# Cross-attention followed by three quantised LoRA feed-forward blocks with residuals

A Trainium2 kernel in raw Bass, and a series of changes to it. Each change is traced through the code, then its result is given.

The kernel cuts 8192 tokens into 16 chunks of 512 and runs five engine queues inside one `nc.Block()`. In the attention phase, written as `chunk`, each chunk is normalised and projected, the query and key projections are split into fp16 high and low parts that travel through DRAM into `q_stack` and `k_stack`, and the scores are shifted by their maximum, exponentiated and normalised before the value and output projections add into `x_all`. Weights are transposed, dequantised and merged with their LoRA terms before and during the first chunks, through PSUM banks that the attention uses later. The feed-forward phase, written as `step`, pipelines three blocks of two layers over the chunks and stores the result. All order between engines and DMAs comes from explicit semaphores.

## The inputs

The reference program's inputs, by name, type and shape:

~~~text
x: float32 [128, 64, 128]
ctx_1024: float32 [128, 64, 128]
L0_xattn_Wk_w: float32 [128, 128]
L0_xattn_Wk_b: float32 [128]
L0_xattn_Wq_w: float32 [128, 128]
L0_xattn_Wq_b: float32 [128]
L0_xattn_Wv_w: float32 [128, 128]
L0_xattn_Wv_b: float32 [128]
L0_xattn_Wo_w: float32 [128, 128]
L0_xattn_Wo_b: float32 [128]
L0_ffn_qweights: int32 [6, 128, 128]
L0_ffn_scales: float32 [6, 128, 8]
L0_ffn_biases: float32 [6, 128]
L0_ffn_lora_a: float32 [6, 32, 128]
L0_ffn_lora_b: float32 [6, 128, 32]
L0_ffn_ln_gamma: float32 [3, 128]
L0_ffn_ln_beta: float32 [3, 128]
~~~

## The kernel

This version passes the check below. Parts that the changes do not touch are left out, as marked.

~~~python
from contextlib import ExitStack
import concourse.bass as bass
from concourse import mybir
F32 = mybir.dt.float32
F16 = mybir.dt.float16
BF16 = mybir.dt.bfloat16
I32 = mybir.dt.int32
ALU = mybir.AluOpType
ACT = mybir.ActivationFunctionType
AX_X = mybir.AxisListType.X
BATCH, SEQ, D = 128, 64, 128
HEADS = 16
DH = D // HEADS
TOKENS = BATCH * SEQ
P = 128
TILE = P
CHUNK = 512
TPC = CHUNK // TILE
NCHUNK = TOKENS // CHUNK
PPC = CHUNK // (2 * SEQ)
GROUPS = 4
SLOTS = HEADS // GROUPS
ROWS_PER_SLOT = DH * 2 * 2
GROUP = 16
NSC = D // GROUP
RANK = 32
NLIN = 6
NBLK = 3
EPS = 1e-5
SCALE = 1.0 / (DH ** 0.5)
STACK_DMAS = SLOTS + 2
ROW_BQ, ROW_BK, ROW_BV, ROW_BO = 0, 1, 2, 3
ROW_BL = 4
ROW_GAMMA = ROW_BL + NLIN
ROW_BETA = ROW_GAMMA + NBLK
NROWS = ROW_BETA + NBLK
BIAS_ROWS = [ROW_BV, ROW_BO, ROW_BL, ROW_BL + 2, ROW_BL + 4]
STAGES = 8
EARLY = {13: (0,), 14: (1, 2), 16: (3, 4)}
FIRST_STEP = 5
def build(nc, x, ctx_in, wk, bk, wq, bq, wv, bv, wo, bo, qw, qs, qb, la, lb, gamma, beta, out):
    x_t = x.rearrange("b s d -> (b s) d").rearrange("(c t p) d -> c p t d", t=TPC, p=P)
    ctx_t = ctx_in.rearrange("b s d -> (b s) d").rearrange("(c t p) d -> c p t d", t=TPC, p=P)
    out_t = out.rearrange("b s d -> (b s) d").rearrange("(c t p) d -> c p t d", t=TPC, p=P)
    x_pt = x.rearrange("b s d -> (b s) d").rearrange("(c t p) d -> p c t d", t=TPC, p=P)
    q_dram = nc.dram_tensor("q_parts", [NCHUNK, P, 2, 2 * CHUNK], F16, kind="Internal").ap()
    k_dram = nc.dram_tensor("k_parts", [NCHUNK, P, 2, CHUNK], F16, kind="Internal").ap()
    with ExitStack() as es:
        def sb(name, shape, dt=F32):
            return es.enter_context(nc.sbuf_tensor(name, shape, dt))
        def ps(name, shape, dt=F32):
            return es.enter_context(nc.psum_tensor(name, shape, dt))
        def sem(name):
            return es.enter_context(nc.semaphore(name))
        ident = sb("ident", [P, P])
        ident_bf = sb("ident_bf", [P, P], BF16)
        neg_ident = sb("neg_ident", [P, P], F16)
        minus_half = sb("minus_half", [P, 2 * TPC])
        w_in = {k: sb("w_in_" + k, [P, P]) for k in "qkvo"}
        rows = sb("rows", [NROWS, P])
        rows_h = sb("rows_h", [NROWS, P])
        qw_in = sb("qw_in", [P, NLIN, P], I32)
        qs_in = sb("qs_in", [P, NLIN, NSC])
        la_in = [sb("la_in0", [P, P]), sb("la_in1", [2 * RANK, P])]
        lb_in = sb("lb_in", [P, NLIN, RANK])
        w_t = {k: sb("w_t_" + k, [P, P]) for k in "qkv"}
        wo_split = sb("wo_split", [P, 2, 2, P])
        wo_t = sb("wo_t", [P, 2, 2, P])
        cols = sb("cols", [P, NROWS])
        cols_h = sb("cols_h", [P, NROWS])
        row_mid = sb("row_mid", [NROWS, P], BF16)
        row_r1 = sb("row_r1", [NROWS, P])
# ... lines 73 to 111 left out
        att_ps = ps("att_ps", [P, CHUNK])
        wo_ps = ps("wo_ps", [P, CHUNK])
        work0 = ps("work0", [P, CHUNK])
        work1 = ps("work1", [P, CHUNK])
        bank = [score_ps[0][:, 0:CHUNK], score_ps[0][:, CHUNK:], score_ps[1][:, 0:CHUNK], score_ps[1][:, CHUNK:],
                att_ps[:, :], wo_ps[:, :], work0[:, :], work1[:, :]]
        s_qk_load = sem("s_qk_load")
# ... lines 119 to 124 left out
        s_split = sem("s_split")
        s_tr = sem("s_tr")
        s_wready = sem("s_wready")
        s_pick = sem("s_pick")
        s_deq = sem("s_deq")
        s_lbt_ps = sem("s_lbt_ps")
        s_lbt = sem("s_lbt")
        s_lora = sem("s_lora")
        s_weff = sem("s_weff")
        s_lint_ps = sem("s_lint_ps")
        s_lint = sem("s_lint")
        s_xin = [sem(f"s_xin{i}") for i in range(3)]
        s_xnext = [sem(f"s_xnext{i}") for i in range(2)]
        s_ctxin = [sem(f"s_ctxin{i}") for i in range(2)]
        s_aggr = sem("s_aggr")
        s_bn = sem("s_bn")
        s_stats = sem("s_stats")
        s_rstd = sem("s_rstd")
        s_nmr = sem("s_nmr")
        s_xln = sem("s_xln")
        s_xln_ps = sem("s_xln_ps")
        s_xln_t = sem("s_xln_t")
# ... lines 147 to 150 left out
        s_q_rest, s_k_rest = sem("s_q_rest"), sem("s_k_rest")
        s_q_lo, s_k_lo = sem("s_q_lo"), sem("s_k_lo")
        s_q_out, s_k_out = sem("s_q_out"), sem("s_k_out")
        s_stack = [sem(f"s_stack{i}") for i in range(2)]
        s_v_ps = sem("s_v_ps")
        s_v = sem("s_v")
# ... lines 157 to 178 left out
        def live(c):
            return not isinstance(c, int) or 0 <= c < NCHUNK
        def some(count):
            return not isinstance(count, int) or count > 0
        def query0(pair, b):
            return 256 * (pair // 2) + SEQ * (pair % 2) + TILE * b
        def chunks(eng, body, step):
            for c in range(-3, 2):
                body(c, c % 2, c // 2)
            with eng.Fori(1, 6) as i:
                body(2 * i, 0, i)
                body(2 * i + 1, 1, i)
            for c in range(12, NCHUNK + 2):
                body(c, c % 2, c // 2)
                for t in EARLY.get(c, ()):
                    step(t, t % 2)
        def steps(eng, body):
            for t in range(FIRST_STEP, 8):
                body(t, t % 2)
            with eng.Fori(4, 8) as i:
                body(2 * i, 0)
                body(2 * i + 1, 1)
            for t in range(16, NCHUNK + STAGES - 1):
                body(t, t % 2)
        def first_layer_bank(v, t):
            return bank[6] if isinstance(t, int) and t == 2 else bank[3 - v]
        def transpose_bank(v, t):
            return bank[3] if isinstance(t, int) and t < FIRST_STEP else (None, bank[5], bank[4], bank[3])[v]
        def second_layer_bank(v, t):
            return bank[6] if isinstance(t, int) and t < FIRST_STEP else (None, bank[4], bank[3], bank[6])[v]
        block = es.enter_context(nc.Block())
        @block.sync
        def _(sp):
            sp.dma_start(x_all[:, 0, :, :], x_t[0]).then_inc(s_xin[0], 16)
            for k, src in (("q", wq), ("k", wk)):
                sp.dma_start(w_in[k][:, :], src).then_inc(s_qk_load, 16)
            sp.dma_start(ctx_sb[0][:, :, :], ctx_t[0]).then_inc(s_ctxin[0], 16)
            for r, src in ((ROW_BQ, bq), (ROW_BK, bk), (ROW_BV, bv), (ROW_BO, bo)):
                sp.dma_start(rows[r:r + 1, :], src.rearrange("(a n) -> a n", a=1)).then_inc(s_row_load, 16)
            sp.dma_start(rows[ROW_BL:ROW_BL + NLIN, :], qb).then_inc(s_row_load, 16)
            sp.dma_start(rows[ROW_GAMMA:ROW_GAMMA + NBLK, :], gamma).then_inc(s_row_load, 16)
            sp.dma_start(rows[ROW_BETA:ROW_BETA + NBLK, :], beta).then_inc(s_row_load, 16)
            sp.dma_start(x_all[:, 1, :, :], x_t[1]).then_inc(s_xin[1], 16)
            for k, src in (("v", wv), ("o", wo)):
                sp.dma_start(w_in[k][:, :], src).then_inc(s_vo_load, 16)
            def chunk(c, par, half):
                if isinstance(c, int) and c == -2:
                    sp.dma_start(x_all[:, 2:4, :, :], x_pt[:, 2:4, :, :]).then_inc(s_xin[2], 16)
                    sp.dma_start(qw_in[:, :, :], qw.rearrange("l o d -> o l d")).then_inc(s_fload, 16)
                    sp.dma_start(qs_in[:, :, :], qs.rearrange("l o s -> o l s")).then_inc(s_fload, 16)
                    la_rows = la.rearrange("l r d -> (l r) d")
                    sp.dma_start(la_in[0][:, :], la_rows[0:P, :]).then_inc(s_fload, 16)
                    sp.dma_start(la_in[1][:, :], la_rows[P:, :]).then_inc(s_fload, 16)
                    sp.dma_start(lb_in[:, :, :], lb.rearrange("l o r -> o l r")).then_inc(s_fload, 16)
                if live(c + 2):
                    sp.wait_ge(s_q_lo, c + 3)
                    sp.dma_start(q_dram[c + 2], parts[par][:, 0, :, :].rearrange("f l t -> f (l t)").unsqueeze(1)
                                 .broadcast_to([P, 2, 2 * CHUNK])).then_inc(s_q_out, 16)
                if live(c + 4):
                    if live(c + 2):
                        sp.wait_ge(s_ctx_ps, c + 3)
                    sp.dma_start(ctx_sb[par][:, :, :], ctx_t[c + 4]).then_inc(s_ctxin[par], 16)
                    if not isinstance(c, int) or c >= 0:
                        sp.dma_start(x_all[:, c + 4, :, :], x_t[c + 4]).then_inc(s_xnext[par], 16)
                if live(c + 2):
                    if live(c):
                        sp.wait_ge(s_scores, PPC * (c + 1))
                    sp.wait_ge(s_k_lo, c + 3)
                    sp.dma_start(k_dram[c + 2], parts[par][:, 1, :, :]).then_inc(s_k_out, 16)
                    if isinstance(c, int) and c < 0:
                        sp.wait_ge(s_const, c + 8)
                    sp.wait_ge(s_q_out, 16 * (c + 3))
                    src = q_dram[c + 2].rearrange("(g s j) a (l t) -> s (j a l) g t", g=GROUPS, s=SLOTS, l=2)
                    for s in range(SLOTS):
                        r = ROWS_PER_SLOT * s
                        sp.dma_start(q_stack[par][r:r + ROWS_PER_SLOT, :, s, :], src[s]).then_inc(s_stack[par], 16)
                    sp.wait_ge(s_k_out, 16 * (c + 3))
                    src = k_dram[c + 2].rearrange("(g r) l t -> (r l) g t", g=GROUPS)
                    for a in range(2):
                        sp.dma_start(k_stack[par][a:P:2, :, :], src).then_inc(s_stack[par], 16)
            def step(t, par):
                k = t - 7
                if live(k):
                    sp.wait_ge(p_out, k + 1)
                    sp.dma_start(out_t[k], x_all[:, k, :, :]).then_inc(s_store, 16)
            chunks(sp, chunk, step)
            steps(sp, step)
            sp.wait_ge(s_store, 16 * NCHUNK)
        @block.gpsimd
        def _(pool):
# ... lines 269 to 273 left out
            pool.wait_ge(s_const, 3)
            def chunk(c, par, half):
                if isinstance(c, int) and c == -2:
                    nc.gpsimd.memset(bias3[:, :], 0.0).then_inc(s_const, 1)
                    nc.gpsimd.memset(wo_split[:, :, :, :], 0.0).then_inc(s_const, 1)
                    nc.gpsimd.memset(q_stack[0][:, :, :, :].bitcast(F32), 0.0).then_inc(s_const, 1)
                if isinstance(c, int) and c == -1:
                    nc.gpsimd.memset(q_stack[1][:, :, :, :].bitcast(F32), 0.0).then_inc(s_const, 1)
                    for i in range(2):
                        nc.gpsimd.memset(v_diag[i][:, :], 0.0).then_inc(s_const, 1)
                for p in range(PPC):
                    n = PPC * c + p
                    mc = c - (p == 0)
                    if live(mc):
                        m = n - 1
                        pool.wait_ge(s_rz, m + 1)
                        e = probs[(p - 1) % 4]
                        nc.gpsimd.tensor_tensor(e[:, :, :], e[:, :, :],
                                                rz[(p - 1) % 4][:, :].unsqueeze(1).broadcast_to([P, HEADS, SEQ]),
                                                ALU.mult).then_inc(s_probs, 1)
                    if p == 1 and live(c + 3):
                        pool.wait_ge(s_stats, c + 4)
                        if some(c + 3):
                            pool.wait_ge(s_xln, c + 3)
                        nc.gpsimd.tensor_tensor(rstd[:, :], veps[:, :], minus_half[:, 0:TPC], ALU.pow).then_inc(s_rstd, 1)
                        pool.wait_ge(s_rstd, c + 4)
                        nc.gpsimd.tensor_tensor(nmr[:, :], negmean[:, :], rstd[:, :], ALU.mult).then_inc(s_nmr, 1)
# ... lines 301 to 307 left out
            def step(t, par):
                if live(t) or live(t - 6):
                    if live(t - 7):
                        pool.wait_ge(p_z[3], t - 6)
                    norm_scales(0, 0 if live(t) else TPC, 2 * TPC if live(t - 6) else TPC, t + 1)
                if live(t - 4) or live(t - 2):
                    if live(t - 5):
                        pool.wait_ge(p_z[2], t - 4)
                    if live(t - 3):
                        pool.wait_ge(p_z[1], t - 2)
                    norm_scales(1, 0 if live(t - 4) else TPC, 2 * TPC if live(t - 2) else TPC, t - 1)
                if live(t):
                    if some(t - 1):
                        pool.wait_ge(p_zt[0], t - 1)
                    nc.gpsimd.tensor_tensor(z[0][par][:, :, :], x_all[:, t, :, :],
                                            rs2[0][:, 0:TPC].unsqueeze(2).broadcast_to([P, TPC, D]),
                                            ALU.mult).then_inc(p_z0, 1)
                    pool.wait_ge(p_nmr[0], t + 1)
                    pool.wait_ge(p_z0, t + 1)
                    nc.gpsimd.tensor_tensor(z[0][par][:, :, :], z[0][par][:, :, :],
                                            nmr2[0][:, 0:TPC].unsqueeze(2).broadcast_to([P, TPC, D]),
                                            ALU.add).then_inc(p_z[0], 1)
# ... lines 330 to 332 left out
        def _(dve):
            dve.wait_ge(s_const, 2)
            nc.vector.tensor_copy(ident_bf[:, :], ident[:, :]).then_inc(s_cast, 1)
            nc.vector.tensor_scalar(neg_ident[:, :], ident[:, :], -1.0, None, ALU.mult).then_inc(s_cast, 1)
            def small_weights():
                nc.vector.tensor_tensor(pick_a[:, :], ident[:, 0:NROWS], ident[:, 32:32 + NROWS], ALU.add).then_inc(s_pick, 1)
                dve.wait_ge(s_pick, 1)
                nc.vector.tensor_tensor(pick[:, :], pick_a[:, :], ident[:, 64:64 + NROWS], ALU.add).then_inc(s_pick, 1)
                dve.wait_ge(s_pick, 2)
                for i, r in enumerate(BIAS_ROWS):
                    nc.vector.tensor_copy(pick_row[:, i, :], pick[:, r:r + 1].broadcast_to([P, P])).then_inc(s_pick, 1)
                dve.wait_ge(s_row_load, 16 * 7)
                nc.vector.tensor_copy(rows_h[:, :].rearrange("p (h j) -> p h j", j=DH),
                                      rows[:, :].rearrange("p (j h) -> p h j", j=DH)).then_inc(s_wperm, 1)
                dve.wait_ge(s_const, 5)
                nc.vector.tensor_copy(bias3[0:NROWS, :], rows[:, :]).then_inc(s_split, 1)
                dve.wait_ge(s_split, 1)
                nc.vector.tensor_tensor(row_r1[:, :], rows[:, :], bias3[0:NROWS, :], ALU.subtract).then_inc(s_split, 1)
                dve.wait_ge(s_split, 2)
                nc.vector.tensor_copy(bias3[32:32 + NROWS, :], row_r1[:, :]).then_inc(s_split, 1)
                nc.vector.tensor_copy(row_mid[:, :], row_r1[:, :]).then_inc(s_split, 1)
                dve.wait_ge(s_split, 4)
                nc.vector.tensor_tensor(row_r2[:, :], row_r1[:, :], row_mid[:, :],
                                        ALU.subtract).then_inc(s_split, 1)
                dve.wait_ge(s_split, 5)
                nc.vector.tensor_copy(bias3[64:64 + NROWS, :], row_r2[:, :]).then_inc(s_split, 1)
                dve.wait_ge(s_vo_load, 16 * 2)
                wo_cols = w_in["o"][:, :].rearrange("p (j o u) -> p o u j", o=2, u=8)
                for o in range(2):
                    for b in range(2):
                        dst = wo_split[:, o, b, :].rearrange("p (u b j) -> p b u j", u=8, b=2)
                        nc.vector.tensor_copy(dst[:, b], wo_cols[:, o]).then_inc(s_wperm, 1)
            def feed_forward_weights():
                dve.wait_ge(s_fload, 16 * 5)
                nc.vector.tensor_scalar(w_deq[:, :, :], qw_in[:, :, :], 1.0 / 7.5, -1.0, ALU.mult,
                                        ALU.add).then_inc(s_deq, 1)
                dve.wait_ge(s_deq, 1)
                nc.vector.tensor_tensor(
                    w_deq[:, :, :].rearrange("p l (s e) -> p (l s) e", e=GROUP),
                    w_deq[:, :, :].rearrange("p l (s e) -> p (l s) e", e=GROUP),
                    qs_in[:, :, :].rearrange("p l s -> p (l s)").unsqueeze(2).broadcast_to([P, NLIN * NSC, GROUP]),
                    ALU.mult).then_inc(s_deq, 1)
                dve.wait_ge(s_lbt_ps, 2)
                nc.vector.tensor_copy(lb_t[0][:, :], bank[4][:, 0:P]).then_inc(s_lbt, 1)
                nc.vector.tensor_copy(lb_t[1][:, :], bank[5][0:2 * RANK, 0:P]).then_inc(s_lbt, 1)
                dve.wait_ge(s_deq, 2)
                for i in range(NLIN):
                    dve.wait_ge(s_lora, i + 1)
                    nc.vector.tensor_tensor(w_eff[:, i, :], bank[i % 4][:, 0:P] if i < 4 else bank[i][:, 0:P],
                                            w_deq[:, i, :], ALU.add).then_inc(s_weff, 1)
            def combine(k, bn_done, step_done, used, done, st, ag, ve, nm):
                dve.wait_ge(bn_done, k + 1)
                nc.vector.tensor_tensor(ag[:, 0, :], st[:, :, 1], st[:, :, 4], ALU.add)
                nc.vector.scalar_tensor_tensor(ag[:, 1, :], st[:, :, 2], EPS * D, st[:, :, 5], ALU.add, ALU.add)
                nc.vector.tensor_tensor(ag[:, 2, :], st[:, :, 1], st[:, :, 4], ALU.subtract).then_inc(step_done, 1)
                dve.wait_ge(step_done, 2 * k + 1)
                nc.vector.scalar_tensor_tensor(ag[:, 3, :], ag[:, 2, :], 0.25, ag[:, 2, :], ALU.mult,
                                               ALU.mult).then_inc(step_done, 1)
                dve.wait_ge(step_done, 2 * k + 2)
                if some(k):
                    dve.wait_ge(used, k)
                nc.vector.tensor_scalar(nm[:, :], ag[:, 0, :], -0.5, None, ALU.mult)
                nc.vector.scalar_tensor_tensor(ve[:, :], ag[:, 1, :], 1.0 / D, ag[:, 3, :], ALU.mult,
                                               ALU.add).then_inc(done, 1)
            def chunk(c, par, half):
                if isinstance(c, int) and c == -2:
                    small_weights()
                for p in range(PPC):
                    n = PPC * c + p
                    if isinstance(c, int) and c == -1 and p == 3:
                        feed_forward_weights()
                    if live(c):
                        dve.wait_ge(s_scores, n + 1)
                        if some(n - 1):
                            dve.wait_ge(s_shifted, n - 1)
                        nc.vector.tensor_reduce(negmax[p % 2][:, :],
                                                score_ps[p % 2][:, :].rearrange("p (h k) -> p k h", k=SEQ),
                                                AX_X, ALU.max, negate=True).then_inc(s_negmax, 1)
                    if p == 1 and live(c + 3):
                        if isinstance(c, int) and c + 3 < 3:
                            dve.wait_ge(s_xin[c + 3], 16)
                        elif not isinstance(c, int) or c + 3 >= 4:
                            dve.wait_ge(s_xnext[1 - par], 16 * (half + par))
                        for t in range(TPC):
                            ins = nc.vector.bn_stats(stats[:, t, :], x_all[:, c + 3, t, :])
                        ins.then_inc(s_bn, 1)
                        combine(c + 3, s_bn, s_aggr, s_nmr, s_stats, stats, agg, veps, negmean)
                    mc = c - (p == 0)
                    if live(mc):
                        m = n - 1
                        q = (p - 1) % 2
                        dve.wait_ge(s_exp, m + 1)
                        nc.vector.tensor_reduce(zsum[q][:, :], probs[(p - 1) % 4][:, :, :].rearrange("p h k -> p k h"),
                                                AX_X, ALU.add).then_inc(s_zsum, 1)
                        dve.wait_ge(s_zsum, m + 1)
                        if some(m - 3):
                            dve.wait_ge(s_probs, m - 3)
                        nc.vector.reciprocal(rz[(p - 1) % 4][:, :], zsum[q][:, :]).then_inc(s_rz, 1)
                    if p == 3 and live(c - 2):
                        dve.wait_ge(s_wo, c - 1)
                        nc.vector.tensor_tensor(x_all[:, c - 2, :, :],
                                                wo_ps[:, :].rearrange("p (t d) -> p t d", t=TPC),
                                                x_all[:, c - 2, :, :], ALU.add).then_inc(s_x2, 1)
            def batch_stats(b, lo, hi, count):
                combine(count - 1, p_bn[b], p_mv[b], p_nmr[b], p_st[b], st2[b][:, lo:hi, :], ag2[b][:, :, lo:hi],
                        ve2[b][:, lo:hi], nm2[b][:, lo:hi])
            def step(t, par):
                if isinstance(t, int) and t <= FIRST_STEP:
                    dve.wait_ge(s_x2, t + 1 if t < FIRST_STEP else NCHUNK)
                if live(t):
                    for i in range(TPC):
                        ins = nc.vector.bn_stats(st2[0][:, i, :], x_all[:, t, i, :])
                if live(t - 6):
                    dve.wait_ge(p_y[3], t - 5)
                    for i in range(TPC):
                        ins = nc.vector.bn_stats(st2[0][:, TPC + i, :], bank[0][:, TILE * i:TILE * (i + 1)])
                if live(t) or live(t - 6):
                    ins.then_inc(p_bn[0], 1)
                    batch_stats(0, 0 if live(t) else TPC, 2 * TPC if live(t - 6) else TPC, t + 1)
                if live(t - 4):
                    dve.wait_ge(p_y[2], t - 3)
                    for i in range(TPC):
                        ins = nc.vector.bn_stats(st2[1][:, i, :], bank[1][:, TILE * i:TILE * (i + 1)])
                if live(t - 2):
                    dve.wait_ge(p_y[1], t - 1)
                    for i in range(TPC):
                        ins = nc.vector.bn_stats(st2[1][:, TPC + i, :], first_layer_bank(1, t)[:, TILE * i:TILE * (i + 1)])
                if live(t - 4) or live(t - 2):
                    ins.then_inc(p_bn[1], 1)
                    batch_stats(1, 0 if live(t - 4) else TPC, 2 * TPC if live(t - 2) else TPC, t - 1)
                for v, k in ((3, t - 7), (2, t - 5), (1, t - 3)):
                    if live(k):
                        q = (par - 2 * v - 1) % 2
                        dve.wait_ge(p_c[v], k + 1)
                        if v == 3:
                            if some(k):
                                dve.wait_ge(p_ht, k)
                        elif some(k - 1):
                            dve.wait_ge(p_h[v + 1], k - 1)
                        nc.vector.scalar_tensor_tensor(h[v][0 if v == 3 else q][:, :], second_layer_bank(v, t),
                                                       cols[:, ROW_BL + 2 * v - 1:ROW_BL + 2 * v],
                                                       h[v - 1][q][:, :], ALU.add, ALU.add).then_inc(p_h[v], 1)
                if live(t - 7):
                    k = t - 7
                    dve.wait_ge(p_ht, k + 1)
                    nc.vector.tensor_tensor(x_all[:, k, :, :], bank[5].rearrange("p (t d) -> p t d", t=TPC),
                                            x_all[:, k, :, :], ALU.add).then_inc(p_out, 1)
            chunks(dve, chunk, step)
            steps(dve, step)
        @block.scalar
        def _(act):
            def transposed(i):
                act.wait_ge(s_tr, (1, 2, 4)[i])
                nc.scalar.activation(w_t["qkv"[i]][:, :].rearrange("p (h j) -> p h j", j=DH),
                                     bank[i][:, 0:P].rearrange("p (j h) -> p h j", j=DH), ACT.Copy).then_inc(s_wready, 1)
            transposed(0)
            transposed(1)
            def feed_forward_weights():
                for i in range(NLIN):
                    act.wait_ge(s_lint_ps, i + 1)
                    nc.scalar.activation(lin_t[:, i, :], bank[i][:, 0:P] if i < 4 else bank[i % 4][:, P:2 * P],
                                         ACT.Copy).then_inc(s_lint, 1)
            def chunk(c, par, half):
                if isinstance(c, int) and c == -2:
                    act.wait_ge(s_tr, 3)
                    nc.scalar.activation(cols[:, :], bank[3][:, 0:NROWS], ACT.Copy).then_inc(s_wready, 1)
                    nc.scalar.activation(cols_h[:, :], bank[3][:, NROWS:2 * NROWS], ACT.Copy).then_inc(s_wready, 1)
                if isinstance(c, int) and c == -1:
                    transposed(2)
                    act.wait_ge(s_tr, 5)
                    nc.scalar.activation(wo_t[:, :, :, :].rearrange("p o b n -> p (o b n)"), bank[4],
                                         ACT.Copy).then_inc(s_wready, 1)
                def exponentials(p):
                    n = PPC * c + p
                    act.wait_ge(s_shifted, n + 1)
                    if some(n - 3):
                        act.wait_ge(s_pv, n - 3)
                    nc.scalar.activation(probs[p][:, :, :].rearrange("p h k -> p (h k)"), score_ps[p % 2][:, :],
                                         ACT.Exp, scale=SCALE).then_inc(s_exp, 1)
                if live(c):
                    exponentials(0)
                if live(c + 2):
                    act.wait_ge(s_ctx_ps, c + 3)
                    if some(c + 1):
                        act.wait_ge(s_v_ps, c + 1)
                    nc.scalar.activation(ctx_tr[par][:, :], work1[:, :], ACT.Copy).then_inc(s_ctx_t, 1)
                    act.wait_ge(s_xln_ps, c + 3)
                    if some(c + 2):
                        act.wait_ge(s_q_ps, c + 2)
                    nc.scalar.activation(xln_t[:, :], work0[:, :], ACT.Copy).then_inc(s_xln_t, 1)
                if live(c):
                    exponentials(1)
                if live(c + 2):
                    act.wait_ge(s_q_ps, c + 3)
                    if some(c + 1):
                        act.wait_ge(s_q_out, 16 * (c + 1))
                    if isinstance(c, int) and c == -2:
                        act.wait_ge(s_wready, 4)
                    nc.scalar.activation(parts[par][:, 0, 0, :], work0[:, :], ACT.Identity,
                                         bias=cols_h[:, ROW_BQ:ROW_BQ + 1]).then_inc(s_q_hi, 1)
                    act.wait_ge(s_q_rest, c + 3)
                    nc.scalar.activation(parts[par][:, 0, 1, :], work0[:, :], ACT.Identity,
                                         bias=cols_h[:, ROW_BQ:ROW_BQ + 1]).then_inc(s_q_lo, 1)
                if live(c - 1):
                    act.wait_ge(s_pv, PPC * c)
                    if some(c - 2):
                        act.wait_ge(s_wo, c - 2)
                    nc.scalar.activation(att_t[1 - par][:, :, :].rearrange("p o t -> p (o t)"), att_ps[:, :],
                                         ACT.Copy).then_inc(s_att_t, 1)
                if live(c):
                    exponentials(2)
                if live(c + 2):
                    act.wait_ge(s_k_ps, c + 3)
                    if some(c + 1):
                        act.wait_ge(s_k_out, 16 * (c + 1))
                    nc.scalar.activation(parts[par][:, 1, 0, :], work1[:, :], ACT.Identity,
                                         bias=cols_h[:, ROW_BK:ROW_BK + 1]).then_inc(s_k_hi, 1)
                    act.wait_ge(s_k_rest, c + 3)
                    nc.scalar.activation(parts[par][:, 1, 1, :], work1[:, :], ACT.Identity,
                                         bias=cols_h[:, ROW_BK:ROW_BK + 1]).then_inc(s_k_lo, 1)
                if isinstance(c, int) and c == -1:
                    feed_forward_weights()
                if live(c):
                    exponentials(3)
                if live(c + 1):
                    act.wait_ge(s_v_ps, c + 2)
                    if live(c - 1):
                        act.wait_ge(s_pv, PPC * c)
                    elif isinstance(c, int) and c == -1:
                        act.wait_ge(s_const, 9)
                    for b in range(2):
                        dst = v_diag[1 - par][SEQ * b:SEQ * (b + 1), :].rearrange("p (u a e) -> p u a e", a=4, e=16)
                        ins = nc.scalar.activation(
                            dst[:, :, 0:4:3, DH * b:DH * (b + 1)],
                            work0[SEQ * b:SEQ * (b + 1), :].rearrange("p (u s j) -> p u s j", s=2, j=DH), ACT.Copy)
                    ins.then_inc(s_v, 1)
                if live(c + 3):
# ... lines 570 to 572 left out
                    for t in range(TPC):
                        ins = nc.scalar.activation(xln[:, t, :], x_all[:, c + 3, t, :], ACT.Identity,
                                                   bias=nmr[:, t:t + 1], scale=rstd[:, t:t + 1])
                    ins.then_inc(s_xln, 1)
            def normalise(v, k, b, lo, count, src):
                act.wait_ge(p_nmr[b], count)
                if some(k):
# ... lines 580 to 584 left out
            def step(t, par):
                for v, k in ((3, t - 7), (2, t - 5), (1, t - 3)):
                    if live(k):
                        act.wait_ge(p_zt[v], k + 1)
                        if some(k):
                            act.wait_ge(p_c[v], k)
                        nc.scalar.activation(g[v - 1][:, :], transpose_bank(v, t), ACT.Gelu,
                                             bias=cols[:, ROW_BETA + v - 1:ROW_BETA + v],
                                             scale=cols[:, ROW_GAMMA + v - 1:ROW_GAMMA + v]).then_inc(p_g[v], 1)
                if live(t - 6):
                    normalise(3, t - 6, 0, TPC, t + 1, bank[0])
                if live(t - 4):
                    normalise(2, t - 4, 1, 0, t - 1, bank[1])
                if live(t - 2):
                    normalise(1, t - 2, 1, TPC, t - 1, first_layer_bank(1, t))
                if live(t - 1):
                    k = t - 1
                    act.wait_ge(p_zt[0], k + 1)
                    if some(k - 1):
                        act.wait_ge(p_h[1], k - 1)
                    nc.scalar.activation(h[0][(par - 1) % 2][:, :], bank[7], ACT.Copy).then_inc(p_h[0], 1)
            chunks(act, chunk, step)
            steps(act, step)
        @block.tensor
        def _(pe):
            pe.wait_ge(s_const, 2)
            pe.wait_ge(s_qk_load, 16 * 2)
            for i, k in enumerate("qk"):
                nc.tensor.transpose(bank[i][:, 0:P], w_in[k][:, :], ident[:, :]).then_inc(s_tr, 1)
            pe.wait_ge(s_wperm, 1)
            nc.tensor.transpose(bank[3][:, 0:NROWS], rows[:, :], ident[0:NROWS, 0:NROWS])
            nc.tensor.transpose(bank[3][:, NROWS:2 * NROWS], rows_h[:, :],
                                ident[0:NROWS, 0:NROWS]).then_inc(s_tr, 1)
            pe.wait_ge(s_wready, 2)
            pe.wait_ge(s_cast, 2)
            def value_and_output_weights():
                pe.wait_ge(s_vo_load, 16 * 2)
                nc.tensor.transpose(bank[2][:, 0:P], w_in["v"][:, :], ident[:, :]).then_inc(s_tr, 1)
                pe.wait_ge(s_wperm, 5)
                for o in range(2):
                    for b in range(2):
                        ins = nc.tensor.transpose(bank[4][:, P * (2 * o + b):P * (2 * o + b + 1)],
                                                  wo_split[:, o, b, :], ident[:, :])
                ins.then_inc(s_tr, 1)
            def feed_forward_weights():
                pe.wait_ge(s_fload, 16 * 5)
                pe.wait_ge(s_wready, 6)
                pe.wait_ge(s_pick, 2 + len(BIAS_ROWS))
                pe.wait_ge(s_split, 6)
                lb_cols = lb_in[:, :, :].rearrange("p l r -> p (l r)")
                nc.tensor.transpose(bank[4][:, 0:P], lb_cols[:, 0:P], ident[:, :]).then_inc(s_lbt_ps, 1)
                nc.tensor.transpose(bank[5][0:2 * RANK, 0:P], lb_cols[:, P:], ident[:, :]).then_inc(s_lbt_ps, 1)
                pe.wait_ge(s_lbt, 2)
                for i in range(NLIN):
                    r = RANK * (i % 4)
                    nc.tensor.matmul(bank[i][:, 0:P], lb_t[i // 4][r:r + RANK, :], la_in[i // 4][r:r + RANK, :],
                                     start=True, stop=True).then_inc(s_lora, 1)
                for i in range(NLIN):
                    pe.wait_ge(s_weff, i + 1 if i < 4 else NLIN)
                    if i >= 4:
                        pe.wait_ge(s_lint, i - 3)
                    nc.tensor.transpose(bank[i][:, 0:P] if i < 4 else bank[i % 4][:, P:2 * P], w_eff[:, i, :],
                                        ident[:, :]).then_inc(s_lint_ps, 1)
            def bias_rows(dst, which, head_major=False):
                src = bias3[:, :].rearrange("p (j h) -> p h j", j=DH) if head_major else bias3[:, :]
                src = src.unsqueeze(1).broadcast_to([P, TPC] + list(src.shape[1:]))
                nc.tensor.matmul(dst, pick_row[:, which, :], src, start=True, stop=False, skip_group_check=True)
            def project_out(t, att):
                b, u = t % 2, t // 2
                for o in range(2):
                    ins = nc.tensor.matmul(wo_ps[:, TILE * t:TILE * (t + 1)], att[:, o, TILE * u:TILE * (u + 1)],
                                           wo_t[:, o, b, :], start=False, stop=o == 1, skip_group_check=True)
                return ins
            def chunk(c, par, half):
                if isinstance(c, int) and c == -1:
                    value_and_output_weights()
                for p in range(PPC):
# ... lines 662 to 665 left out
                    if live(mc):
# ... lines 667 to 669 left out
                        if mp == 0:
                            mh = half if par == 0 else half + 1
                            pe.wait_ge(s_stack[mb], 16 * STACK_DMAS * (mh + 1))
                            if isinstance(c, int) and c == -1:
                                pe.wait_ge(s_lint, NLIN)
# ... lines 675 to 691 left out
                    if p == 0 and live(c + 2):
                        pe.wait_ge(s_ctxin[par], 16 * (half + 2))
                        if some(c + 2):
                            pe.wait_ge(s_k_lo, c + 2)
# ... lines 696 to 707 left out
                    if p == 3 and live(c + 1):
                        if live(c + 2):
                            pe.wait_ge(s_q_lo, c + 3)
                        elif some(c + 1):
                            pe.wait_ge(s_v, c + 1)
# ... lines 713 to 763 left out
            def transpose_z(v, k, dst, i=0):
                pe.wait_ge(p_z[v], k + 1)
                for t in range(TPC):
                    ins = nc.tensor.transpose(dst[:, TILE * t:TILE * (t + 1)], z[v][i][:, t, :], ident[:, :])
                ins.then_inc(p_zt[v], 1)
            def first_layer(v, hk, dst):
                bias_rows(dst, 1 + v)
                for t in range(TPC):
                    ins = nc.tensor.matmul(dst[:, TILE * t:TILE * (t + 1)], hk[:, TILE * t:TILE * (t + 1)],
                                           lin_t[:, 2 * v - 2, :], start=False, stop=True, skip_group_check=True)
                ins.then_inc(p_y[v], 1)
            def step(t, par):
                if isinstance(t, int):
                    if t == 1:
                        pe.wait_ge(s_k_lo, NCHUNK)
                    elif t == 2:
                        pe.wait_ge(s_v, NCHUNK)
                    elif t == 3:
                        pe.wait_ge(s_exp, PPC * NCHUNK)
                    elif t == FIRST_STEP:
                        pe.wait_ge(s_x2, NCHUNK)
                for v, k in ((3, t - 6), (2, t - 4), (1, t - 2)):
                    if live(k):
                        pe.wait_ge(p_h[v - 1], k + 1)
                        if some(k):
                            pe.wait_ge(p_z[v], k)
                        first_layer(v, h[v - 1][(par - 2 * v) % 2], first_layer_bank(v, t))
                if live(t - 7):
                    if live(t - 6):
                        pe.wait_ge(p_h[2], t - 5)
                    transpose_z(3, t - 7, transpose_bank(3, t))
                if live(t - 5):
                    if live(t - 4):
                        pe.wait_ge(p_h[1], t - 3)
                    transpose_z(2, t - 5, transpose_bank(2, t))
                if live(t - 3):
                    if live(t - 8):
                        pe.wait_ge(p_out, t - 7)
                    transpose_z(1, t - 3, transpose_bank(1, t))
                if live(t - 1):
                    if some(t - 1):
                        pe.wait_ge(p_h[0], t - 1)
                    transpose_z(0, t - 1, bank[7], 1 - par)
                for v, k in ((3, t - 7), (2, t - 5), (1, t - 3)):
                    if live(k):
                        pe.wait_ge(p_g[v], k + 1)
                        if some(k):
                            pe.wait_ge(p_h[v], k)
                        nc.tensor.matmul(second_layer_bank(v, t), lin_t[:, 2 * v - 1, :], g[v - 1][:, :], start=True,
                                         stop=True).then_inc(p_c[v], 1)
                if live(t - 7):
                    pe.wait_ge(p_h[3], t - 6)
                    if live(t - 8):
                        pe.wait_ge(p_out, t - 7)
                    for i in range(TPC):
                        ins = nc.tensor.transpose(bank[5][:, TILE * i:TILE * (i + 1)],
                                                  h[3][0][:, TILE * i:TILE * (i + 1)], ident[:, :])
                    ins.then_inc(p_ht, 1)
            chunks(pe, chunk, step)
            steps(pe, step)
_INS = ["x", "ctx_1024", "L0_xattn_Wk_w", "L0_xattn_Wk_b", "L0_xattn_Wq_w", "L0_xattn_Wq_b", "L0_xattn_Wv_w",
        "L0_xattn_Wv_b", "L0_xattn_Wo_w", "L0_xattn_Wo_b", "L0_ffn_qweights", "L0_ffn_scales", "L0_ffn_biases",
        "L0_ffn_lora_a", "L0_ffn_lora_b", "L0_ffn_ln_gamma", "L0_ffn_ln_beta"]
def kernel(**inputs):
# ... lines 828 to 833 left out
    for name in _INS:
        a = _np.ascontiguousarray(inputs[name])
        arrays[f"in_{name}"] = a
        args.append(nc.dram_tensor(f"in_{name}", a.shape, _mybir.dt.from_np(a.dtype), kind="ExternalInput").ap())
    args.append(nc.dram_tensor("out_0", (BATCH, SEQ, D), F32, kind="ExternalOutput").ap())
# ... lines 839 to 842 left out
~~~

## The check

Each version is built for the chip and then run in the instruction-level simulator with its race detector on. The run must end, and the outputs must be finite and agree with the reference within bounds. A version can fail by a data race (a PSUM bank conflict among them), a semaphore race, a deadlock, NaN or inf, wrong values, a read of memory that it has not written, or a refusal by the build. The simulator fills memory that was never written with NaN and refuses most reads of bytes that still belong to an earlier tile.

## Change 1, to the kernel above

~~~diff
--- before.py
+++ after.py
@@ -373,8 +373,8 @@
                     qs_in[:, :, :].rearrange("p l s -> p (l s)").unsqueeze(2).broadcast_to([P, NLIN * NSC, GROUP]),
                     ALU.mult).then_inc(s_deq, 1)
                 dve.wait_ge(s_lbt_ps, 2)
-                nc.vector.tensor_copy(lb_t[0][:, :], bank[4][:, 0:P]).then_inc(s_lbt, 1)
-                nc.vector.tensor_copy(lb_t[1][:, :], bank[5][0:2 * RANK, 0:P]).then_inc(s_lbt, 1)
+                nc.vector.tensor_copy(lb_t[0][:, :], bank[0][:, 0:P]).then_inc(s_lbt, 1)
+                nc.vector.tensor_copy(lb_t[1][:, :], bank[1][0:2 * RANK, 0:P]).then_inc(s_lbt, 1)
                 dve.wait_ge(s_deq, 2)
                 for i in range(NLIN):
                     dve.wait_ge(s_lora, i + 1)
~~~

The change makes the vector engine fill `lb_t[0]` and `lb_t[1]` from `bank[0]` and `bank[1]` instead of `bank[4]` and `bank[5]`. Two things are to be checked: whether the banks read after `s_lbt_ps` reaches 2 are those into which the tensor engine transposes `lb_in`, and whether these reads are ordered against every other access to `bank[0]` and `bank[1]`.

In the tensor engine's `feed_forward_weights`, one transpose sends `lb_cols[:, 0:P]` into `bank[4][:, 0:P]` and a second sends `lb_cols[:, P:]` into `bank[5][0:2 * RANK, 0:P]`; each adds 1 to `s_lbt_ps`. Banks 4 and 5 are `att_ps` and `wo_ps`, while banks 0 and 1 are the two halves of `score_ps[0]`. The wait for 2 thus announces data in banks that the vector engine no longer reads. The first 128 columns of banks 0 and 1 were filled by the early transposes of `w_in["q"]` and `w_in["k"]`.

Those transposes stand earlier on the tensor queue, and the Trainium skill's page "PSUM — Partial Sum Buffer" says that matmuls complete in program order. The matmuls that next overwrite banks 0 and 1 wait for `pe.wait_ge(s_lbt, 2)`, which the two copies supply. The reads are ordered and the bytes are finite.

So `lb_t[0]` and `lb_t[1]` hold transposed attention weights. All six LoRA products, hence every `w_eff[:, i, :]` and the output, are computed from the wrong matrix.

Verdict: it gives wrong values.

Result: the version gave wrong values.

~~~text
output 0 (128, 64, 128): relative error 5.145e-01 (under 2e-2 is asked for); farthest at (46, 18, 115): 16.898290634155273 for 0.6421754956245422
~~~

## Change 2, to the kernel above

~~~diff
--- before.py
+++ after.py
@@ -526,8 +526,6 @@
                     act.wait_ge(s_q_ps, c + 3)
                     if some(c + 1):
                         act.wait_ge(s_q_out, 16 * (c + 1))
-                    if isinstance(c, int) and c == -2:
-                        act.wait_ge(s_wready, 4)
                     nc.scalar.activation(parts[par][:, 0, 0, :], work0[:, :], ACT.Identity,
                                          bias=cols_h[:, ROW_BQ:ROW_BQ + 1]).then_inc(s_q_hi, 1)
                     act.wait_ge(s_q_rest, c + 3)
@@ -550,8 +548,6 @@
                     act.wait_ge(s_k_rest, c + 3)
                     nc.scalar.activation(parts[par][:, 1, 1, :], work1[:, :], ACT.Identity,
                                          bias=cols_h[:, ROW_BK:ROW_BK + 1]).then_inc(s_k_lo, 1)
-                if isinstance(c, int) and c == -1:
-                    feed_forward_weights()
                 if live(c):
                     exponentials(3)
                 if live(c + 1):
~~~

The change removes from the scalar engine's `chunk` the wait for `s_wready` to reach 4 and the call of `feed_forward_weights`. Two things are to be checked: whether the writes of `cols_h` are complete before the activations into `parts` read it as a bias, and whether `lin_t` is still written and `s_lint` still reaches the `NLIN` for which the tensor engine waits.

The scalar engine writes `cols_h` at the start of chunk -2, taking `s_wready` to 4, and reads it as a bias later in that chunk. Between them stand the activations into `ctx_tr` and `xln_t` and the waits on `s_ctx_ps`, `s_xln_ps` and `s_q_ps`; the wait that named this write is gone. In this kernel, where semaphores only rise, losing a wait cannot stall a queue, so this place does not decide whether the program ends.

The only instruction that adds to `s_lint` is the activation into `lin_t` in the scalar engine's `feed_forward_weights`, which is now never called. Its six increments become zero, and `lin_t` stays unwritten. The tensor engine transposes layers 0 to 3, then at `i == 4` meets `pe.wait_ge(s_lint, i - 3)`: 1 is asked for and 0 is there.

Its first scores also lie behind `pe.wait_ge(s_lint, NLIN)`. Without scores the vector engine waits in chunk 0 for `s_scores` 1, the Pool engine for `s_rz` 1, and sync for `s_q_lo` 3, which the scalar engine adds only after `exponentials(0)`. No queue can move.

Verdict: it deadlocks.

Result: the version deadlocked.

~~~text
DeadlockException: Deadlock detected!
simulate(): machine quiescent with 18 timeline(s) still parked — deadlock:
  core 0 I-104: parked on SemWait { wait: SyncWait { sync_type: semaphore, id: 141, ant_name: Some("s_q_lo"), wait_mode: sem_ge_imm, wait_value: Some(3), wait_reg: None }, receive_overhead_ns: 0 }
  core 0 I-2023: parked on SemWait { wait: SyncWait { sync_type: semaphore, id: 147, ant_name: Some("s_v_ps"), wait_mode: sem_ge_imm, wait_value: Some(1), wait_reg: None }, receive_overhead_ns: 4 }
  core 0 I-2804: parked on DeviceAcquire { device: Engine { engine: PE, component: WAIT_STAGE }, role: OTHER, parts: DeviceParts { mask: 65535, mode: 0 } }
[cut]
~~~

## Change 3, to the kernel above

~~~diff
--- before.py
+++ after.py
@@ -20,7 +20,7 @@
 PPC = CHUNK // (2 * SEQ)
 GROUPS = 4
 SLOTS = HEADS // GROUPS
-ROWS_PER_SLOT = DH * 2 * 2
+TERMS = 4
 GROUP = 16
 NSC = D // GROUP
 RANK = 32
@@ -28,7 +28,7 @@
 NBLK = 3
 EPS = 1e-5
 SCALE = 1.0 / (DH ** 0.5)
-STACK_DMAS = SLOTS + 2
+STACK_DMAS = TERMS * SLOTS + TERMS
 ROW_BQ, ROW_BK, ROW_BV, ROW_BO = 0, 1, 2, 3
 ROW_BL = 4
 ROW_GAMMA = ROW_BL + NLIN
@@ -43,8 +43,7 @@
     ctx_t = ctx_in.rearrange("b s d -> (b s) d").rearrange("(c t p) d -> c p t d", t=TPC, p=P)
     out_t = out.rearrange("b s d -> (b s) d").rearrange("(c t p) d -> c p t d", t=TPC, p=P)
     x_pt = x.rearrange("b s d -> (b s) d").rearrange("(c t p) d -> p c t d", t=TPC, p=P)
-    q_dram = nc.dram_tensor("q_parts", [NCHUNK, P, 2, 2 * CHUNK], F16, kind="Internal").ap()
-    k_dram = nc.dram_tensor("k_parts", [NCHUNK, P, 2, CHUNK], F16, kind="Internal").ap()
+    parts_dram = nc.dram_tensor("qk_parts", [NCHUNK, 2, 2, P, CHUNK], F16, kind="Internal").ap()
     with ExitStack() as es:
         def sb(name, shape, dt=F32):
             return es.enter_context(nc.sbuf_tensor(name, shape, dt))
@@ -133,8 +132,7 @@
         s_weff = sem("s_weff")
         s_lint_ps = sem("s_lint_ps")
         s_lint = sem("s_lint")
-        s_xin = [sem(f"s_xin{i}") for i in range(3)]
-        s_xnext = [sem(f"s_xnext{i}") for i in range(2)]
+        s_xin = [sem(f"s_xin{i}") for i in range(4)]
         s_ctxin = [sem(f"s_ctxin{i}") for i in range(2)]
         s_aggr = sem("s_aggr")
         s_bn = sem("s_bn")
@@ -230,32 +228,34 @@
                     sp.dma_start(la_in[0][:, :], la_rows[0:P, :]).then_inc(s_fload, 16)
                     sp.dma_start(la_in[1][:, :], la_rows[P:, :]).then_inc(s_fload, 16)
                     sp.dma_start(lb_in[:, :, :], lb.rearrange("l o r -> o l r")).then_inc(s_fload, 16)
-                if live(c + 2):
-                    sp.wait_ge(s_q_lo, c + 3)
-                    sp.dma_start(q_dram[c + 2], parts[par][:, 0, :, :].rearrange("f l t -> f (l t)").unsqueeze(1)
-                                 .broadcast_to([P, 2, 2 * CHUNK])).then_inc(s_q_out, 16)
                 if live(c + 4):
                     if live(c + 2):
                         sp.wait_ge(s_ctx_ps, c + 3)
                     sp.dma_start(ctx_sb[par][:, :, :], ctx_t[c + 4]).then_inc(s_ctxin[par], 16)
-                    if not isinstance(c, int) or c >= 0:
-                        sp.dma_start(x_all[:, c + 4, :, :], x_t[c + 4]).then_inc(s_xnext[par], 16)
                 if live(c + 2):
+                    sp.wait_ge(s_q_lo, c + 3)
+                    sp.dma_start(parts_dram[c + 2, 0].rearrange("l f t -> f l t"),
+                                 parts[par][:, 0, :, :]).then_inc(s_q_out, 16)
                     if live(c):
                         sp.wait_ge(s_scores, PPC * (c + 1))
                     sp.wait_ge(s_k_lo, c + 3)
-                    sp.dma_start(k_dram[c + 2], parts[par][:, 1, :, :]).then_inc(s_k_out, 16)
+                    sp.dma_start(parts_dram[c + 2, 1].rearrange("l f t -> f l t"),
+                                 parts[par][:, 1, :, :]).then_inc(s_k_out, 16)
+                    sp.wait_ge(s_q_out, 16 * (c + 3))
                     if isinstance(c, int) and c < 0:
                         sp.wait_ge(s_const, c + 8)
-                    sp.wait_ge(s_q_out, 16 * (c + 3))
-                    src = q_dram[c + 2].rearrange("(g s j) a (l t) -> s (j a l) g t", g=GROUPS, s=SLOTS, l=2)
-                    for s in range(SLOTS):
-                        r = ROWS_PER_SLOT * s
-                        sp.dma_start(q_stack[par][r:r + ROWS_PER_SLOT, :, s, :], src[s]).then_inc(s_stack[par], 16)
+                    for t in range(TERMS):
+                        src = parts_dram[c + 2, 0, t % 2].rearrange("(g s j) t -> s j g t", g=GROUPS, s=SLOTS)
+                        for s in range(SLOTS):
+                            r = 32 * t + DH * s
+                            sp.dma_start(q_stack[par][r:r + DH, :, s, :], src[s]).then_inc(s_stack[par], 16)
                     sp.wait_ge(s_k_out, 16 * (c + 3))
-                    src = k_dram[c + 2].rearrange("(g r) l t -> (r l) g t", g=GROUPS)
-                    for a in range(2):
-                        sp.dma_start(k_stack[par][a:P:2, :, :], src).then_inc(s_stack[par], 16)
+                    for t in range(TERMS):
+                        sp.dma_start(k_stack[par][32 * t:32 * t + 32, :, :],
+                                     parts_dram[c + 2, 1, t // 2].rearrange("(g r) t -> r g t", g=GROUPS)
+                                     ).then_inc(s_stack[par], 16)
+                if isinstance(c, int) and c == -1:
+                    sp.dma_start(x_all[:, 4:, :, :], x_pt[:, 4:, :, :]).then_inc(s_xin[3], 16)
             def step(t, par):
                 k = t - 7
                 if live(k):
@@ -411,8 +411,8 @@
                     if p == 1 and live(c + 3):
                         if isinstance(c, int) and c + 3 < 3:
                             dve.wait_ge(s_xin[c + 3], 16)
-                        elif not isinstance(c, int) or c + 3 >= 4:
-                            dve.wait_ge(s_xnext[1 - par], 16 * (half + par))
+                        if isinstance(c, int) and c + 3 == 4:
+                            dve.wait_ge(s_xin[3], 16)
                         for t in range(TPC):
                             ins = nc.vector.bn_stats(stats[:, t, :], x_all[:, c + 3, t, :])
                         ins.then_inc(s_bn, 1)
~~~

The change stages the query and key parts in one `parts_dram`, fills the stacks in `TERMS` blocks of 32 rows, and loads `x_all` from chunk 4 on with one DMA. Two things are to be checked: whether `q_stack` and `k_stack` pair the same feature and each high-low combination once on every row, and whether the single `s_xin[3]` wait orders all later reads of `x_all`.

Row `32 * t + DH * s + j` of `q_stack` takes feature `32g + 8s + j` of part `t % 2`. Row `32 * t + r` of `k_stack` takes feature `32g + r` of part `t // 2`, and `r = 8s + j` is the same feature. For `t` = 0 to 3 the pairs (query, key) are (0,0), (1,0), (0,1), (1,1), each once. Rows of other slots keep the zeros from Pool, awaited as `s_const` 6 and 7. One chunk issues 16 query and 4 key DMAs, and `STACK_DMAS` is 4 * 4 + 4 = 20. The refill of a buffer stands behind `sp.wait_ge(s_scores, PPC * (c + 1))`, so no later DMA can fill the count early.

`s_xin[2]` covers chunks 2 and 3. The load of `x_all[:, 4:, :, :]` is one DMA on its own semaphore, so 16 means that all of it landed. The vector engine waits for it at `c + 3 == 4`, that is at `c` = 1, an unrolled chunk, ahead of its `bn_stats` on chunks 4 to 15. Its residual write to chunk 4 comes at `c` = 6. The scalar engine reads a chunk of `x_all` with the `rstd` and `nmr` that Pool makes behind `pool.wait_ge(s_stats, c + 4)`, that is, after the vector engine's statistics of that chunk, and the change leaves this order as it was. Both places hold.

Verdict: it passes the check.

Result: the version passed the check.

## Change 4, on top of change 3

~~~diff
--- before.py
+++ after.py
@@ -28,7 +28,7 @@
 NBLK = 3
 EPS = 1e-5
 SCALE = 1.0 / (DH ** 0.5)
-STACK_DMAS = TERMS * SLOTS + TERMS
+STACK_DMAS = SLOTS + 2
 ROW_BQ, ROW_BK, ROW_BV, ROW_BO = 0, 1, 2, 3
 ROW_BL = 4
 ROW_GAMMA = ROW_BL + NLIN
~~~

The change sets `STACK_DMAS` to `SLOTS + 2` in place of `TERMS * SLOTS + TERMS`. Two things are to be checked: whether `16 * STACK_DMAS` equals what the DMAs of one chunk add to `s_stack[par]`, and whether the tensor engine's wait on `s_stack[mb]` holds its reads of `q_stack` and `k_stack` until every DMA of that chunk has landed.

In one chunk the sync engine issues, for each of four `t`, four DMAs into `q_stack[par]`, and then four into `k_stack[par]`: 20 DMAs, each adding 16 to `s_stack[par]`, 320 in all. `SLOTS + 2` is 6, so `16 * STACK_DMAS` is 96. The awaited count and the added count differ by 224.

The tensor engine's wait is `pe.wait_ge(s_stack[mb], 16 * STACK_DMAS * (mh + 1))`. At `c` = -1, `half` is -1 and `mh` is 0, so it asks for 96. The DMAs of a chunk share this semaphore and no wait separates one query DMA from the next. The Trainium skill's page "DMA: Bandwidth & Descriptors" says that completion is not FIFO per issuing engine and that increments of DMAs in flight on one semaphore mix. Any increments that sum to 96 may open the wait, from the first six DMAs or from others.

Even the first six would cover only `t` = 0 and two slots of `t` = 1, with `k_stack` untouched. For `mh` = 1 the wait asks for 192, already passed by the first chunk's 320. The score operands are not guarded.

Verdict: it fails with a semaphore race.

Result: the version failed with a semaphore race.

~~~text
SemaphoreRace: PE (I-2950) waits for semaphore $144 s_stack0 >= 96, which can be met by SP (I-81) (incremented it to 16), SP (I-82) (incremented it to 32), SP (I-83) (incremented it to 48), SP (I-84) (incremented it to 64), SP (I-85) (incremented it to 80), SP (I-86) (incremented it to 96) and also by SP (I-95) (incremented it to 240), SP (I-96) (incremented it to 256), SP (I-98) (incremented it to 272), SP (I-99) (incremented it to 288), SP (I-100) (incremented it to 304), SP (I-101) (incremented it to 320): on hardware the wait may pass after either.
~~~
